# A change to a kernel

A Trainium2 kernel in raw Bass. Each change is traced through the code before it is run; then its result is given, and at the end why.

## The inputs

The reference program's inputs, by name, type and shape:

~~~text
x: float32 [1, 4096, 512]
ctx_1024: float32 [1, 3202, 512]
itok_BxS2_4_31999: int32 [1, 3202]
ctxb_2048x64: float32 [1, 3202, 64]
L0_xattn_A: float32 [64, 64]
L0_xattn_Bmat: float32 [512, 64]
L0_xattn_Cmat: float32 [64, 512]
L0_xattn_W_in: float32 [512, 512]
L0_xattn_b_in: float32 [512]
L0_xattn_W_qkv: float32 [1536, 512]
L0_xattn_b_qkv: float32 [1536]
L0_xattn_W_o: float32 [512, 512]
L0_xattn_b_o: float32 [512]
L0_xattn_W_prog: float32 [512, 64]
L0_xattn_b_prog: float32 [512]
L0_xattn_g1: float32 [512]
L0_xattn_beta1: float32 [512]
L0_xattn_g2: float32 [512]
L0_xattn_beta2: float32 [512]
~~~

## The kernel

This version passes the check below. Parts that the changes do not touch are left out, as marked.

~~~python
from contextlib import ExitStack
import concourse.bass as bass
from concourse import mybir
F32 = mybir.dt.float32
F32R = mybir.dt.float32r
I32 = mybir.dt.int32
ALU = mybir.AluOpType
ACT = mybir.ActivationFunctionType
AX_X = mybir.AxisListType.X
P = 128
T = 4096
KEYS = 3202
# ... lines 13 to 17 left out
HD = H // NH
SD = 64
EPS = 1e-5
SCALE = HD ** -0.5
GT = 2
GW = GT * P
X_G = T // GW
C_G = KPAD // GW
NG = X_G + C_G
# ... lines 27 to 29 left out
LN_SLOTS = 6
# ... lines 31 to 33 left out
BLOCKS = T // QB
# ... lines 35 to 41 left out
M_FIRST = NM + 2 * M_LEAD
def maxima_of(u, j):
    if u == 0:
        first, last = M_FIRST * j // NJ, M_FIRST * (j + 1) // NJ
    else:
        first = M_FIRST + 2 * (NJ * (u - 1) + j)
        last = first + 2
    return [(i // NM + 1, i % NM) for i in range(first, min(last, NM * (UNITS - 1)))]
def turn_step(u):
    return NJ - M_LEAD if u else NM * NJ // M_FIRST + 1
PAIR_ORDER = [2, 3, 0, 1]
K_PARTS = 4
A_TILES = [1, 5, 9, 13, 17, 21, 24]
B_TILES = [3, 7, 11, 15, 19]
P_TILES = [t for t in range(NT) if t not in A_TILES + B_TILES]
P_SUMS = len(P_TILES) + 1
PT_SLOTS = 6
def added(u, t):
    return u > 0 and t % 2 == 1
def tiles_added(u):
# ... lines 62 to 67 stand in the diff
    if value > 0:
        eng.wait_ge(sem, value)
def projected(n):
    return 4 * (n + 1) if n < X_G else 4 * X_G + 6 * (n + 1 - X_G)
def x_slot(n):
    return n % X_SLOTS if n < NG - 1 else (NG - 1 - 4) % X_SLOTS
def x_before(n):
    return n - X_SLOTS if n < NG - 1 else n - 4
def x_turn(n):
    return sum(x_slot(m) == x_slot(n) for m in range(n + 1))
def unit(w):
    return w % BLOCKS, PAIR_ORDER[w // BLOCKS]
def k_slot(w):
    return PAIRS - 2 + w // BLOCKS % 2
def p_sum(u, t):
    return P_SUMS * u + P_TILES.index(t) + 1
def a_sum(u, t):
    return 16 * ((len(A_TILES) + 1) * (u // 2) + A_TILES.index(t) + 1)
def b_sum(u, t):
    return 16 * (len(B_TILES) * u + B_TILES.index(t) + 1)
def build(nc, x, ctx, ctxb, w_qkv_t, w_o_t, w_in, bmat, w_prog_t, a_t, cmat, cols, bo_rows, b_prog, out):
    es = ExitStack()
    with es:
        base = -(-nc.sbuf_base // 32) * 32
        es.enter_context(nc.sbuf_tensor("arena", [P, 53200], F32))
        def at(name, shape, offset, dt=F32):
            return nc.alloc_sbuf_tensor_at(name, shape, dt, offset=base + 4 * offset)
        def sem(name):
            return es.enter_context(nc.semaphore(name))
# ... lines 97 to 100 left out
        o_scratch = nc.dram_tensor("o_scratch", [BLOCKS, 2, PAIRS, P, QB], F32).ap()
        VV = PAIRS * 2 * KPAD
        RR = VV + NT * H
# ... lines 104 to 113 left out
        n0 = at("n0", [P, 2, FC, GW], RR + 8192, F32R)
# ... lines 115 to 118 left out
        def q_stage(slot, lo):
            return kk[:, 1 + slot, lo, 0:FC * GW].rearrange("p (c k) -> p c k", c=FC)
# ... lines 121 to 149 left out
        ones = at("ones", [P, HD], RR + 12864)
        w_u = at("w_u", [P, FC, SD], RR + 12928)
        col = at("col", [P, 8, FC], RR + 13184)
        small = at("small", [P, 48], RR + 13216)
        stats = small[:, 0:12].rearrange("p (t s) -> p t s", t=GT)
        mv = small[:, 12:16].rearrange("p (t s) -> p t s", t=GT)
        ve = small[:, 16:18]
        yi = small[:, 18:20].bitcast(I32)
        ya = at("ya", [P, LN_SLOTS, GT], RR + 11776)
        yb = small[:, 24:26]
        nmr = at("nmr", [P, LN_SLOTS, GT], RR + 11792)
        cu = [small[0:SD, 30:31], small[SD:2 * SD, 30:31]]
        pad = small[:, 31:32]
        bqkv = small[:, 32:44].rearrange("p (w c) -> p w c", w=3)
        wo_raw = at("wo_raw", [P, FC, H], 10752)
        wo_hl = at("wo_hl", [P, 2, FC, H], 12800, F32R)
        og = at("og", [P, OG_SLOTS, 2, FC, GW], 6656, F32R)
        xb = at("xb", [P, 2, GT, H], 16896)
        bo = at("bo", [P, H], 18944)
# ... lines 169 to 175 stand in the diff
        s_all = at("s_all", [P, T], 6656)
        def x1(d):
            return x1_first[:, GT * d:GT * (d + 1)] if d < 10 else x1_last[:, GT * (d - 10):GT * (d - 9)]
        u_high = at("u_high", [P, T], RR)
        c1 = at("c1", [P, H], RR + 8192, F32R)
        c2 = at("c2", [P, H], RR + 8704, F32R)
        s1 = at("s1", [P, 2, GW], RR + 9216, F32R)
        s2 = at("s2", [P, 2, GW], RR + 9728, F32R)
        cb_sb = at("cb_sb", [P, NT, SD], RR + 4608)
        wp_sb = at("wp_sb", [SD, H], RR + 6272)
        bp = at("bp", [1, H], RR + 6784)
        cb_sum = at("cb_sum", [P, SD], RR + 7296)
        c_aug = at("c_aug", [SD + 1, H], RR + 7360)
        at_sb = at("at_sb", [P, SD], RR + 7872)
        mean = at("mean", [SD, 1], RR + 8000)
        flag_f = at("flag_f", [1, 2], RR + 8008)
        flag = at("flag", [1, 1], RR + 8016, I32)
# ... lines 193 to 203 stand in the diff
        ps = es.enter_context(nc.psum_tensor("ps", [P, 8, 512], F32))
        cols_loaded = sem("cols_loaded"); w_loaded = [sem("wq_loaded"), sem("wk_loaded"), sem("wv_loaded")]
        win_loaded = sem("win_loaded")
        consts = sem("consts"); ones_set = sem("ones_set")
        bias_mm = sem("bias_mm"); bias_ready = sem("bias_ready")
        wu_mm = sem("wu_mm"); wu_raw = sem("wu_raw"); cu_mm = sem("cu_mm"); wu_ready = sem("wu_ready")
        wq_hi = sem("wq_hi"); wq_lo = sem("wq_lo"); w_scaled = sem("w_scaled"); wkv_hi = sem("wkv_hi"); wkv_lo = sem("wkv_lo")
        xs_loaded = [sem(f"xs_loaded_{i}") for i in range(X_SLOTS)]
        ln_step = sem("ln_step"); ln_ready = sem("ln_ready"); normed = sem("normed"); turned = sem("turned")
        n_hi = sem("n_hi"); n_ready = sem("n_ready"); proj_done = sem("proj_done")
        q_hi = sem("q_hi"); q_ready = sem("q_ready"); q_stored = [sem("q_stored_0"), sem("q_stored_1")]
        k_stored = sem("k_stored"); k_loaded = sem("k_loaded")
        v_ready = sem("v_ready"); k_hi = sem("k_hi"); k_ready = sem("k_ready")
        qh_loaded = [sem(f"qh_loaded_{i}") for i in range(3)]; ql_loaded = [sem(f"ql_loaded_{i}") for i in range(2)]
        max_done = sem("max_done"); max_taken = sem("max_taken"); max_ready = sem("max_ready")
        max_turned = sem("max_turned"); shift_ready = sem("shift_ready")
        scored = sem("scored"); sh_stored = sem("sh_stored"); shb_loaded = sem("shb_loaded")
        shifted = sem("shifted"); exped = sem("exped"); pv_done = sem("pv_done")
        added_a = [sem("added_a_0"), sem("added_a_1")]; added_b = sem("added_b"); added_p = sem("added_p"); sum_spread = sem("sum_spread")
        den_taken = sem("den_taken"); den8_loaded = sem("den8_loaded"); rden_ready = sem("rden_ready")
        rden_stored = sem("rden_stored"); rdenb_loaded = sem("rdenb_loaded"); o_taken = sem("o_taken"); o_scaled = sem("o_scaled")
        o_hi = sem("o_hi"); o_lo = sem("o_lo"); o_stored = sem("o_stored")
        wo_loaded = sem("wo_loaded"); bo_loaded = sem("bo_loaded"); wo_hi = sem("wo_hi"); wo_lo = sem("wo_lo")
        bvb_ready = sem("bvb_ready"); bo_mm = sem("bo_mm"); bo_ready = sem("bo_ready")
        og_loaded = [sem(f"og_loaded_{i}") for i in range(OG_SLOTS)]; x2_loaded = [sem("x2_loaded_0"), sem("x2_loaded_1")]
        xb_ready = sem("xb_ready"); y_done = sem("y_done"); x1_ready = sem("x1_ready")
        ln2_ready = sem("ln2_ready"); normed2 = sem("normed2"); n2_turned = sem("n2_turned"); n2t_ready = sem("n2t_ready")
        u_done = sem("u_done"); u_ready = sem("u_ready")
        mod_loaded = sem("mod_loaded"); cb_summed = sem("cb_summed"); mean_mm = sem("mean_mm"); mean_ready = sem("mean_ready")
# ... lines 233 to 239 stand in the diff
        def halves(ap):
            return ap.rearrange("p (c k) -> p c k", c=2)
        def scan_halves():
            return ((h, slice(h * NCH // 2, (h + 1) * NCH // 2)) for h in (0, 1))
        @block.sync
        def _(sp):
            def load_xs(n):
                wait(sp, turned, 2 * (x_before(n) + 1))
                src = x.rearrange("(g t p) f -> g p t f", p=P, t=GT)[n] if n < X_G \
                    else ctx.rearrange("(g t p) f -> g p t f", p=P, t=GT)[n - X_G]
                sp.dma_start(xs(n)[:, :, :], src).then_inc(xs_loaded[x_slot(n)], 16)
            def store_q(n):
                sp.wait_ge(q_ready, FC * (n + 1))
                b, half = n // 2, n % 2
                for lo in (0, 1):
                    sp.dma_start(q_scratch[b, lo].rearrange("c p k -> p c k")[:, :, half * GW:(half + 1) * GW],
                                 q_stage(n % 2, lo).bitcast(F32)).then_inc(q_stored[n % 2], 16)
            def load_qh(w):
                b, p = unit(w)
# ... lines 259 to 262 left out
            def store_k(g):
                for p in (0, 1):
                    sp.wait_ge(k_ready, FC * g + (p + 1))
                    keys = slice(g * GW, (g + 1) * GW)
                    sp.dma_start(k_scratch[p][:, :, keys], kk[:, p, :, keys].bitcast(F32)).then_inc(k_stored, 16)
            def spread_shift(w):
# ... lines 269 to 271 left out
                wait(sp, shifted, tiles_added(w - 1))
# ... lines 273 to 278 left out
            def spread_rden(u):
# ... lines 280 to 282 left out
                wait(sp, o_scaled, u)
# ... lines 284 to 304 left out
            for n in range(X_SLOTS, NG):
                load_xs(n)
                if 0 <= n - X_SLOTS - 1 < X_G:
                    store_q(n - X_SLOTS - 1)
                if n == X_SLOTS + X_G + 1:
                    for half in (0, 1):
                        sp.wait_ge(q_stored[half], 32 * (X_G // 2))
                    load_qh(0)
                if n - X_SLOTS - 1 >= X_G:
                    store_k(n - X_SLOTS - 1 - X_G)
            for g in range(NG - X_SLOTS - 1 - X_G, C_G - 1):
# ... lines 316 to 325 left out
            def load_og(d):
                for lo in (0, 1):
                    src = o_scratch[d // 2, lo].rearrange("c p k -> p c k")[:, :, (d % 2) * GW:(d % 2 + 1) * GW]
                    sp.dma_start(og[:, d % OG_SLOTS, lo].bitcast(F32), src).then_inc(og_loaded[d % OG_SLOTS], 16)
# ... lines 330 to 333 left out
            for u in range(UNITS):
                wait(sp, scored, NT * u)
# ... lines 336 to 363 left out
            for d in range(2, X_G):
# ... lines 365 to 373 left out
                if d == 7:
# ... lines 375 to 378 left out
                    for half in (0, 1):
                        sp.dma_start(at_sb[half * SD:(half + 1) * SD, :], a_t).then_inc(mod_loaded, 16)
# ... lines 381 to 384 left out
            for d in range(X_G):
# ... lines 386 to 388 left out
            sp.wait_ge(stored, 16 * X_G)
        @block.gpsimd
        def _(pool):
# ... lines 392 to 395 left out
            nc.gpsimd.memset(ones[:, :], 1.0)
# ... lines 397 to 404 left out
            for w in (1, 2):
                pool.wait_ge(bias_mm, w + 1)
                for c in range(FC):
                    nc.gpsimd.tensor_scalar(w3[:, w, c], w3[:, w, c], g1[:, c:c + 1], None, ALU.mult)\
                        .then_inc(w_scaled, 1)
                for c in range(FC):
                    pool.wait_ge(wkv_hi, FC * (w - 1) + (c + 1))
                    nc.gpsimd.tensor_tensor(wkv[:, w - 1, 1, c], w3[:, w, c], wkv[:, w - 1, 0, c].bitcast(F32),
                                            ALU.subtract).then_inc(wkv_lo, 1)
# ... lines 414 to 417 left out
            def add_tile(u, t):
                n, acc = NT * u + t, accp[u % 2]
                pool.wait_ge(exped, n + 1)
                if t == 0:
                    wait(pool, added_a[u % 2], 16 * (len(A_TILES) + 1) * (u // 2))
                    nc.gpsimd.tensor_copy(acc[:, :], pt[n % PT_SLOTS][:, :]).then_inc(added_p, 1)
                else:
                    pool.wait_ge(added_p, p_sum(u, t) - 1)
                    nc.gpsimd.tensor_tensor(acc[:, :], acc[:, :], pt[n % PT_SLOTS][:, :], ALU.add).then_inc(added_p, 1)
            def send_a(u, t):
                n, acc = NT * u + t, acca[u % 2]
                pool.wait_ge(exped, n + 1)
                if t == A_TILES[0]:
                    wait(pool, sum_spread, u - 1)
                    nc.gpsimd.dma_start(acc[:, :], pt[n % PT_SLOTS][:, :]).then_inc(added_a[u % 2], 16)
                else:
                    pool.wait_ge(added_a[u % 2], a_sum(u, t) - 16)
                    nc.gpsimd.dma_start(acc[:, :], pt[n % PT_SLOTS][:, :], accum_op=ALU.add).then_inc(added_a[u % 2], 16)
            def send_b(u, t):
                n = NT * u + t
                pool.wait_ge(exped, n + 1)
                if t == B_TILES[0]:
                    wait(pool, added_p, P_SUMS * u)
                    nc.gpsimd.dma_start(accb[:, :], pt[n % PT_SLOTS][:, :]).then_inc(added_b, 16)
                else:
                    pool.wait_ge(added_b, b_sum(u, t) - 16)
                    nc.gpsimd.dma_start(accb[:, :], pt[n % PT_SLOTS][:, :], accum_op=ALU.add).then_inc(added_b, 16)
            def add_b(u):
# ... lines 446 to 448 left out
                nc.gpsimd.tensor_tensor(acc[:, :], acc[:, :], accb[:, :], ALU.add).then_inc(added_p, 1)
            def send_sum(u):
                pool.wait_ge(added_p, P_SUMS * (u + 1))
                pool.wait_ge(added_a[u % 2], a_sum(u, A_TILES[-1]))
                nc.gpsimd.dma_start(acca[u % 2][:, :], accp[u % 2][:, :], accum_op=ALU.add).then_inc(added_a[u % 2], 16)
            def scale_o(u):
                pool.wait_ge(rdenb_loaded, 32 * (u + 1))
                pool.wait_ge(o_taken, u + 1)
                nc.gpsimd.tensor_tensor(oraw[:, :], oraw[:, :], rdenb[:, :], ALU.mult).then_inc(o_scaled, 1)
            def low_o(u):
                pool.wait_ge(o_hi, u + 1)
                nc.gpsimd.tensor_tensor(ost[:, 1], oraw[:, :], ost[:, 0].bitcast(F32), ALU.subtract).then_inc(o_lo, 1)
            def add_bias(d):
                pool.wait_ge(x2_loaded[d % 2], 16 * (d // 2 + 1))
                for t in range(GT):
                    ins = nc.gpsimd.tensor_tensor(xb[:, d % 2, t], xb[:, d % 2, t], bo[:, :], ALU.add)
# ... lines 465 to 483 left out
            for d in range(2, X_G):
# ... lines 485 to 489 left out
            for d in range(X_G):
                pool.wait_ge(s_hi, d + 1)
                nc.gpsimd.tensor_tensor(s1[SD:2 * SD, d % 2], s_all[0:SD, d * GW:(d + 1) * GW],
                                        s1[0:SD, d % 2].bitcast(F32), ALU.subtract).then_inc(s_lo, 1)
        @block.scalar
        def _(act):
            def norm(n):
                act.wait_ge(ln_ready, n + 1)
                for t in range(GT):
                    ins = nc.scalar.activation(xs(n)[:, t], xs(n)[:, t], ACT.Identity,
                                               bias=nmr1[:, n // 2 % 2, n % 2 * GT + t:n % 2 * GT + t + 1],
                                               scale=ya1[:, n // 2 % 2, n % 2 * GT + t:n % 2 * GT + t + 1])
                ins.then_inc(normed, 1)
            def high_n(n):
                if n > 1:
                    act.wait_ge(proj_done, projected(n - 2))
                for k in (0, 1):
                    act.wait_ge(turned, 2 * n + (k + 1))
                    nc.scalar.activation(n_part(n % 2, 0)[:, 2 * k:2 * k + 2], halves(ps[:, k, :]), ACT.Copy)\
                        .then_inc(n_hi, 1)
            def high_q(n, chunks):
                wait(act, q_stored[n % 2], 32 * (n // 2))
                if n == 0:
                    act.wait_ge(bias_ready, 1)
                for c in chunks:
                    act.wait_ge(proj_done, projected(n - 1) + (c + 1))
                    nc.scalar.activation(q_stage(n % 2, 0)[:, c], ps[:, 2 + c, 0:GW], ACT.Identity,
                                         bias=bqkv[:, 0, c:c + 1]).then_inc(q_hi, 1)
            def take_v(g, t):
                act.wait_ge(proj_done, projected(X_G + g - 1) + (1, 4)[t])
                nc.scalar.activation(v[:, GT * g + t], ps[:, 7, :], ACT.Copy).then_inc(v_ready, 1)
            def high_k(g, c):
                act.wait_ge(proj_done, projected(X_G + g - 1) + (2, 3, 5, 6)[c])
                nc.scalar.activation(kk[:, c, 0, g * GW:(g + 1) * GW], ps[:, 2 + c % 3, 0:GW], ACT.Identity,
                                     bias=bqkv[:, 1, c:c + 1]).then_inc(k_hi, 1)
            act.wait_ge(cols_loaded, 16)
            act.wait_ge(w_loaded[0], 16)
            for c in range(FC):
                nc.scalar.activation(wq(0)[:, c], w3[:, 0, c], ACT.Identity, scale=g1[:, c:c + 1]).then_inc(wq_hi, 1)
# ... lines 529 to 531 left out
            for n in range(NG):
# ... lines 533 to 538 left out
                if n < X_G:
                    high_q(n, range(2 if n == 0 else 0, FC))
                    if 5 <= n < 13:
                        w, c = divmod(n - 5, FC)
                        act.wait_ge(w_scaled, n - 4)
                        nc.scalar.activation(wkv[:, w, 0, c], w3[:, w + 1, c], ACT.Copy).then_inc(wkv_hi, 1)
                else:
                    g = n - X_G
# ... lines 547 to 551 left out
                    if g == 0:
                        for half in (0, 1):
                            act.wait_ge(q_stored[half], 32 * (X_G // 2))
# ... lines 555 to 558 left out
            def shift(w):
# ... lines 560 to 562 left out
                nc.scalar.activation(sh[w % 2][0:HD + 1, :], ps[0:HD + 1, 7, :], ACT.Copy, scale=-1.0)\
                    .then_inc(shift_ready, 1)
            def exp_tile(u, t):
# ... lines 566 to 582 left out
                src = ps[:, b:b + 2, :].rearrange("p a k -> p (a k)")
                if t == NT - 1:
                    nc.scalar.activation(pt[n % PT_SLOTS][:, :], src, ACT.Exp, bias=pad[:, 0:1], scale=SCALE)\
                        .then_inc(exped, 1)
                else:
                    nc.scalar.activation(pt[n % PT_SLOTS][:, :], src, ACT.Exp, scale=SCALE).then_inc(exped, 1)
            def take_o(u):
                act.wait_ge(pv_done, NT * (u + 1))
                wait(act, o_lo, u)
                nc.scalar.activation(oraw[:, :], ps[:, 6, :], ACT.Copy).then_inc(o_taken, 1)
            def take_den(u):
                act.wait_ge(sum_spread, u + 1)
                wait(act, den8_loaded, 32 * u)
                nc.scalar.activation(den_sb[0:HD + 1, :], ps[0:HD + 1, 7, :], ACT.Copy).then_inc(den_taken, 1)
            def high_o(u):
                act.wait_ge(o_scaled, u + 1)
                wait(act, o_stored, 16 * u)
                nc.scalar.activation(ost[:, 0], oraw[:, :], ACT.Copy).then_inc(o_hi, 1)
            shift(0)
            for u in range(UNITS):
                for j in range(NJ):
# ... lines 604 to 611 left out
                    if j == turn_step(u) and u + 1 < UNITS:
                        shift(u + 1)
                    if u == UNITS - 2 and j in (3, 5, 7, 9):
                        c = (j - 3) // 2
                        act.wait_ge(wo_loaded, 16)
                        nc.scalar.activation(wo_hl[:, 0, c], wo_raw[:, c], ACT.Copy).then_inc(wo_hi, 1)
            take_o(UNITS - 1)
            def norm2(d):
                act.wait_ge(ln2_ready, d + 1)
                wait(act, n2_turned, 2 * d)
                for t in range(GT):
                    ins = nc.scalar.activation(xn[:, t], x1(d)[:, t], ACT.Identity,
                                               bias=nmr[:, d % LN_SLOTS, t:t + 1], scale=ya[:, d % LN_SLOTS, t:t + 1])
                ins.then_inc(normed2, 1)
            def take_n2(d):
                wait(act, u_done, d // 2)
                for k in (0, 1):
                    act.wait_ge(n2_turned, 2 * d + (k + 1))
                    nc.scalar.activation(nt[:, d % 2, 2 * k:2 * k + 2], halves(ps[:, 4 + k, :]), ACT.Copy)\
# ... lines 631 to 641 stand in the diff
                if d > 0 and d % 2 == 0:
                    take_u(d // 2 - 1)
                take_n2(d)
                if d == 0:
# ... lines 646 to 651 stand in the diff
                    for rows in (slice(0, SD), slice(SD, 2 * SD)):
# ... lines 653 to 678 stand in the diff
            def link(ins):
                steps[0] += 1
                ins.then_inc(ln_step, 1)
                dve.wait_ge(ln_step, steps[0])
            def inverse_root(mv_, ve_, yi_, yb_, y, mean_rows, out, done, count):
                link(nc.vector.tensor_scalar(ve_, mv_, EPS, None, ALU.add))
                link(nc.vector.tensor_scalar(yi_, ve_.bitcast(I32), 1, None, ALU.logical_shift_right))
                link(nc.vector.tensor_scalar(y.bitcast(I32), yi_, -1, 0x5F3759DF, ALU.mult, ALU.add))
                for _ in range(3):
                    link(nc.vector.tensor_tensor(yb_, y, y, ALU.mult))
                    link(nc.vector.scalar_tensor_tensor(out=yb_, in0=yb_, scalar=-0.5,
                                                        in1=ve_, op0=ALU.mult, op1=ALU.mult))
                    link(nc.vector.scalar_tensor_tensor(out=y, in0=yb_, scalar=1.5,
                                                        in1=y, op0=ALU.add, op1=ALU.mult))
                nc.vector.scalar_tensor_tensor(out=out, in0=mean_rows, scalar=-1.0, in1=y,
                                               op0=ALU.mult, op1=ALU.mult).then_inc(done, count)
            def norm_stats(n, last):
                a = n % 2 * GT
                dve.wait_ge(xs_loaded[x_slot(n)], 16 * x_turn(n))
# ... lines 698 to 701 left out
            def norm_scale(first, last):
                a, b = first % 2 * GT, last % 2 * GT + GT
                wait(dve, normed, first // 2 * 2 - 2)
# ... lines 705 to 710 left out
            def layernorm(slot, src, done):
                for t in range(GT):
                    ins = nc.vector.bn_stats(stats[:, t, :], src(t))
# ... lines 714 to 719 left out
            def low_n(n):
                for k in (0, 1):
                    dve.wait_ge(n_hi, 2 * n + (k + 1))
                    nc.vector.tensor_tensor(n_part(n % 2, 1)[:, 2 * k:2 * k + 2], halves(ps[:, k, :]),
                                            n_part(n % 2, 0)[:, 2 * k:2 * k + 2].bitcast(F32),
                                            ALU.subtract).then_inc(n_ready, 1)
            def low_q(n, chunks):
                for c in chunks:
                    dve.wait_ge(q_hi, FC * n + (c + 1))
                    nc.vector.scalar_tensor_tensor(out=q_stage(n % 2, 1)[:, c], in0=ps[:, 2 + c, 0:GW],
                                                   scalar=bqkv[:, 0, c:c + 1],
                                                   in1=q_stage(n % 2, 0)[:, c].bitcast(F32),
                                                   op0=ALU.add, op1=ALU.subtract).then_inc(q_ready, 1)
            def low_k(g):
                for c in range(FC):
                    dve.wait_ge(k_hi, FC * g + (c + 1))
                    nc.vector.scalar_tensor_tensor(out=kk[:, c, 1, g * GW:(g + 1) * GW], in0=ps[:, 2 + c % 3, 0:GW],
                                                   scalar=bqkv[:, 1, c:c + 1],
                                                   in1=kk[:, c, 0, g * GW:(g + 1) * GW].bitcast(F32),
                                                   op0=ALU.add, op1=ALU.subtract).then_inc(k_ready, 1)
            def take_max(w, m, i):
                if m == 0:
                    wait(dve, max_ready, w)
                dve.wait_ge(max_done, NM * w + (i + 1))
                src = ps[:, 5:7, :] if w == 0 else ps[:, 4:6, :]
                if m < NM - 2:
                    nc.vector.tensor_reduce(mx_part[:, m % QT, :, m // QT], src, AX_X, ALU.max).then_inc(max_taken, 1)
                else:
                    a = 2 * (m - (NM - 2))
                    nc.vector.tensor_reduce(mx_part[:, a:a + 2, :, 6].rearrange("p q h -> p h q"),
                                            src[:, :, 0:2 * TAIL_N].rearrange("p h (q k) -> p h q k", q=2),
                                            AX_X, ALU.max).then_inc(max_taken, 1)
            def row_max(w):
                dve.wait_ge(max_taken, NM * (w + 1))
                wait(dve, max_turned, w)
# ... lines 755 to 759 left out
            for c in range(FC):
                dve.wait_ge(wq_hi, c + 1)
                nc.vector.scalar_tensor_tensor(out=wq(1)[:, c], in0=w3[:, 0, c], scalar=g1[:, c:c + 1],
                                               in1=wq(0)[:, c].bitcast(F32), op0=ALU.mult, op1=ALU.subtract)\
# ... lines 764 to 766 left out
            nc.vector.tensor_tensor(bqkv[:, 0], ps[:, 7, 0:FC], bq, ALU.add).then_inc(bias_ready, 1)
# ... lines 768 to 770 left out
            for n in range(NG):
# ... lines 772 to 781 left out
                if n < X_G:
# ... lines 783 to 787 left out
                    if n == 4:
                        dve.wait_ge(cu_mm, 1)
                        for t in range(GT):
                            nc.vector.tensor_copy(cu[t], ps[0:SD, 6, 0:1])
                        nc.vector.tensor_tensor(w_u[:, :, :], w_u[:, :, :],
                                                g2.rearrange("p (c o) -> p c o", o=1).to_broadcast([P, FC, SD]),
                                                ALU.mult).then_inc(wu_ready, 1)
                    if n == 5:
                        dve.wait_ge(bias_mm, 3)
                        nc.vector.tensor_tensor(bqkv[:, 1:3], ps[:, 7, FC:3 * FC].rearrange("p (w c) -> p w c", w=2),
                                                col[:, 5:7, :], ALU.add).then_inc(bias_ready, 1)
                else:
                    g = n - X_G
# ... lines 801 to 808 left out
            def add_shift(u, t):
# ... lines 810 to 813 left out
                nc.vector.tensor_tensor(ps[:, b:b + 2, :], ps[:, b:b + 2, :], shb[u % 2][:, :, :], ALU.add)\
                    .then_inc(shifted, 1)
            def invert(u):
                dve.wait_ge(den8_loaded, 32 * (u + 1))
                wait(dve, rden_stored, 16 * u)
                nc.vector.reciprocal(rden8[:, :], den8[:, :]).then_inc(rden_ready, 1)
            def low_wo(c):
                dve.wait_ge(wo_hi, c + 1)
                nc.vector.tensor_tensor(wo_hl[:, 1, c], wo_raw[:, c], wo_hl[:, 0, c].bitcast(F32), ALU.subtract)\
                    .then_inc(wo_lo, 1)
            for u in range(UNITS):
                for j in range(NJ):
# ... lines 826 to 843 left out
                    if u == UNITS - 1 and j == 8:
                        dve.wait_ge(bo_mm, 1)
                        dve.wait_ge(bo_loaded, 16)
                        nc.vector.tensor_tensor(bo[:, :], ps[:, 4, :], bo[:, :], ALU.add).then_inc(bo_ready, 1)
            def add_x(d):
                dve.wait_ge(xb_ready, d + 1)
                for t in range(GT):
                    dve.wait_ge(y_done, GT * d + (t + 1))
                    nc.vector.tensor_tensor(x1(d)[:, t, :], ps[:, 2 + t, :], xb[:, d % 2, t], ALU.add)\
                        .then_inc(x1_ready, 1)
            def norm2_scale(d):
                dve.wait_ge(x1_ready, GT * (d + 1))
                wait(dve, normed2, d - LN_SLOTS + 1)
                layernorm(d % LN_SLOTS, lambda t: x1(d)[:, t, :], ln2_ready)
            add_x(0)
            for d in range(X_G):
                if d == 0:
                    add_x(1)
                if d > 1:
                    add_x(d)
                norm2_scale(d)
                if d == 7:
                    invert(UNITS - 1)
                if d == 11:
                    dve.wait_ge(o_scaled, UNITS)
                if d == 10:
                    dve.wait_ge(mod_loaded, 16 * 6)
                    nc.vector.memset(c2[SD:MOD_LO + 1].bitcast(F32), 0.0)
                    nc.vector.memset(s2[SD:MOD_LO + 1].bitcast(F32), 1.0).then_inc(c_cleared, 1)
                    nc.vector.tensor_reduce(cb_sum[:, :], cb_sb[:, :, :].rearrange("p t s -> p s t"), AX_X, ALU.add)\
                        .then_inc(cb_summed, 1)
                if d == 12:
# ... lines 876 to 881 stand in the diff
            dve.wait_ge(c_hi, 1)
# ... lines 883 to 904 stand in the diff
            nc.vector.tensor_scalar(flag[:, :], flag_f[:, 0:1], 0.0, None, ALU.is_le).then_inc(flag_ready, 1)
# ... lines 906 to 914 stand in the diff
                    nc.vector.tensor_tensor(x1(d)[:, t, :], ps[:, 4 + 2 * (d % 2) + t, :],
                                            x1(d)[:, t, :], ALU.add).then_inc(f_added, 1)
        @block.tensor
        def _(pe):
            mm = nc.tensor.matmul
            PASSES = [(k, a, b) for k in range(FC) for a, b in ((0, 0), (0, 1), (1, 0))]
            def turn(n):
                pe.wait_ge(normed, n + 1)
                wait(pe, n_ready, 2 * n)
                for c in range(FC):
                    for t in range(GT):
                        ins = nc.tensor.transpose(ps[:, c // 2, (c % 2) * GW + t * P:(c % 2) * GW + (t + 1) * P],
                                                  xs(n)[:, t, c * P:(c + 1) * P], ident[:, :])
                    if c % 2:
                        ins.then_inc(turned, 1)
            def bias(w, columns):
                pe.wait_ge(w_loaded[w], 16)
                for m in columns:
                    for k in range(FC):
                        ins = mm(ps[:, 7, FC * w + m:FC * w + m + 1], w3[:, w, k, m * P:(m + 1) * P], be1[:, k:k + 1],
# ... lines 935 to 937 left out
            def project_q(n, chunks):
                pe.wait_ge(n_ready, 2 * (n + 1))
                for c in chunks:
                    wait(pe, q_ready, FC * (n - 1) + (c + 1))
                    for i, (k, a, b) in enumerate(PASSES):
                        ins = mm(ps[:, 2 + c, 0:GW], wq(a)[:, k, c * P:(c + 1) * P], n_part(n % 2, b)[:, k],
                                 start=(i == 0), stop=(i == len(PASSES) - 1))
                    ins.then_inc(proj_done, 1)
            def project_v(n, t):
                g = n - X_G
                wait(pe, v_ready, GT * g + t)
                for i, (k, a, b) in enumerate(PASSES):
                    ins = mm(ps[:, 7, :], n_part(n % 2, a)[:, k, t * P:(t + 1) * P], wkv[:, 1, b, k],
                             start=(i == 0), stop=(i == len(PASSES) - 1))
                ins.then_inc(proj_done, 1)
            def project_k(n, c):
                g = n - X_G
                if g == 0 and c < 3:
                    pe.wait_ge(q_ready, FC * (X_G - 1) + (c + 1))
                wait(pe, k_ready, FC * g + 1 if c == 3 else FC * (g - 1) + (4, 2, 3)[c])
                for i, (k, a, b) in enumerate(PASSES):
                    ins = mm(ps[:, 2 + c % 3, 0:GW], wkv[:, 0, a, k, c * P:(c + 1) * P], n_part(n % 2, b)[:, k],
                             start=(i == 0), stop=(i == len(PASSES) - 1))
                ins.then_inc(proj_done, 1)
            def maxima(w, m, i):
                wait(pe, max_taken, NM * w + i)
# ... lines 964 to 968 left out
                for h in (0, 1):
                    r = slice(HD * h, HD * (h + 1))
                    bank = 5 + h if w == 0 else 4 + h
                    if m < NM - 2:
                        a = QB * (m // QT)
                        ins = mm(ps[:, bank, :], q[r, (m % QT) * P:(m % QT + 1) * P], kk[r, p, 0, a:a + QB],
                                 start=True, stop=True)
                    else:
                        for i in (0, 1):
                            qt = 2 * (m - (NM - 2)) + i
                            ins = mm(ps[:, bank, i * TAIL_N:(i + 1) * TAIL_N], q[r, qt * P:(qt + 1) * P],
                                     kk[r, p, 0, TAIL:KEYS], start=True, stop=True)
                ins.then_inc(max_done, 1)
            def turn_max(w):
                pe.wait_ge(max_ready, w + 1)
                wait(pe, den_taken, w - 1)
# ... lines 985 to 989 left out
            bias(0, range(3))
            turn(0)
            bias(0, range(3, FC))
            for n in range(NG):
                if 1 < n < NG - 1:
                    turn(n + 1)
                if n < X_G:
# ... lines 997 to 1004 left out
                    if n == 1:
                        pe.wait_ge(win_loaded, 32)
                        for m in range(FC):
                            for k in range(FC):
                                ins = mm(ps[:, 6, m * SD:(m + 1) * SD], win_sb[:, k, m * P:(m + 1) * P], b_sb[:, k, :],
                                         start=(k == 0), stop=(k == FC - 1))
                        ins.then_inc(wu_mm, 1)
                    if n == 2:
                        pe.wait_ge(bias_ready, 1)
                        bias(1, range(FC))
                        bias(2, range(FC))
                    if n == 3:
                        pe.wait_ge(wu_raw, 1)
                        for k in range(FC):
                            mm(ps[0:SD, 6, 0:1], b_sb[:, k, :], bin_[:, k:k + 1], start=(k == 0), stop=False)
                        for k in range(FC):
                            ins = mm(ps[0:SD, 6, 0:1], w_u[:, k, :], be2[:, k:k + 1], start=False, stop=(k == FC - 1))
                        ins.then_inc(cu_mm, 1)
                else:
                    g = n - X_G
# ... lines 1025 to 1032 left out
                    if g >= 2:
                        wait(pe, k_ready, FC * (2 * ((g - 2) // 2) + 1) + PAIR_ORDER[0] + 1)
# ... lines 1035 to 1049 left out
            def open_tile(u, t):
# ... lines 1051 to 1053 left out
                wait(pe, exped, NT * u + t - 1)
            def shift_scores(u, t, first):
                if t == 0:
                    pe.wait_ge(shift_ready, u + 1)
                for h, r in enumerate(rows):
                    ins = mm(ps[:, 2 * (t % 2) + h, :], ones_row[r, :], sh[u % 2][r, :], start=first, stop=not first)
                if not first:
                    ins.then_inc(scored, 1)
            def scores(u, t, first, last):
                p, b, key = k_slot(u), 2 * (t % 2), slice(t * P, (t + 1) * P)
                for h, r in enumerate(rows):
                    mm(ps[:, b + h, :], kk[r, p, 0, key], qh[u % 3][r, :], start=first, stop=False)
                for h, r in enumerate(rows):
                    mm(ps[:, b + h, :], kk[r, p, 1, key], qh[u % 3][r, :], start=False, stop=False)
                for h, r in enumerate(rows):
                    ins = mm(ps[:, b + h, :], kk[r, p, 0, key], ql[u % 2][r, :], start=False, stop=last)
# ... lines 1070 to 1079 left out
            def pv(u, t):
                n, p = NT * u + t, unit(u)[1]
                if t == 0:
                    wait(pe, o_taken, u)
                pe.wait_ge(exped, n + 1)
                for h in (0, 1):
                    f = P * p + HD * h
                    ins = mm(ps[HD * h:HD * (h + 1), 6, :], v[:, t, f:f + HD], pt[n % PT_SLOTS][:, h * QB:(h + 1) * QB],
                             start=(t == 0), stop=(t == NT - 1))
                ins.then_inc(pv_done, 1)
            def spread_sum(u):
# ... lines 1091 to 1093 left out
                for h in (0, 1):
                    ins = mm(ps[HD * h:HD * (h + 1), 7, :], ones[:, :], acca[u % 2][:, h * QB:(h + 1) * QB], start=True, stop=True)
                ins.then_inc(sum_spread, 1)
            def bias_o():
# ... lines 1098 to 1100 left out
                for k in range(FC):
                    ins = mm(ps[:, 4, :], bvb[:, k, :], wo_raw[:, k, :], start=(k == 0), stop=(k == FC - 1))
# ... lines 1103 to 1138 left out
            def project(d, t):
                pe.wait_ge(og_loaded[d % OG_SLOTS], 32 * (d // OG_SLOTS + 1))
                wait(pe, x1_ready, GT * (d - 1) + (t + 1))
                rows = slice(t * P, (t + 1) * P)
                for i, (k, a, b) in enumerate(PASSES):
                    ins = mm(ps[:, 2 + t, :], og[:, d % OG_SLOTS, a, k, rows], wo_hl[:, b, k],
                             start=(i == 0), stop=(i == len(PASSES) - 1))
                ins.then_inc(y_done, 1)
            def turn2(d):
                pe.wait_ge(normed2, d + 1)
                wait(pe, n2t_ready, 2 * d)
                for c in range(FC):
                    for t in range(GT):
                        ins = nc.tensor.transpose(ps[:, 4 + c // 2, (c % 2) * GW + t * P:(c % 2) * GW + (t + 1) * P],
                                                  xn[:, t, c * P:(c + 1) * P], ident[:, :])
                    if c % 2:
                        ins.then_inc(n2_turned, 1)
            def finish(i):
                pe.wait_ge(n2t_ready, 4 * (i + 1))
                wait(pe, u_ready, i)
                if i == 0:
                    pe.wait_ge(o_taken, UNITS)
                for k in range(FC):
                    for a in (0, 1):
                        ins = mm(ps[SD * a:SD * (a + 1), 6, 0:GW], w_u[:, k, :], nt[:, a, k],
# ... lines 1164 to 1168 left out
                project(d, 0)
                project(d, 1)
            for d in range(X_G):
                if d + AHEAD < X_G:
                    project(d + AHEAD, 0)
                if d > 0 and d % 2 == 0:
                    finish(d // 2 - 1)
                if d + AHEAD < X_G:
                    project(d + AHEAD, 1)
                turn2(d)
                if d == 0:
                    spread_sum(UNITS - 1)
                if d == 6:
                    pe.wait_ge(cb_summed, 1)
                    pe.wait_ge(den_taken, UNITS)
                    mm(ps[0:SD, 7, 0:1], cb_sum[:, :], ones[:, 0:1], start=True, stop=True).then_inc(mean_mm, 1)
                if d == 8:
                    pe.wait_ge(mean_ready, 1)
                    mm(ps[0:1, 7, :], mean[:, :], wp_sb[:, :], start=True, stop=True).then_inc(mod_mm, 1)
# ... lines 1188 to 1210 stand in the diff
                for t in range(GT):
                    wait(pe, f_added, GT * (d - 2) + (t + 1))
                    b = 4 + 2 * (d % 2) + t
                    mm(ps[:, b, :], s1[:, d % 2, t * P:(t + 1) * P], c1[:, :], start=True, stop=False)
                    mm(ps[:, b, :], s2[0:MOD_LO + 1, d % 2, t * P:(t + 1) * P], c2[0:MOD_LO + 1, :], start=False, stop=True)\
                        .then_inc(f_done, 1)
def kernel(**inputs):
    import numpy as np
    import concourse.bacc as bacc
    from concourse.bass_utils import run_bass_kernel_spmd
    g = {k.replace("L0_xattn_", ""): np.asarray(a) for k, a in inputs.items()}
    def column(a):
        return a.reshape(FC, P).T
    def padded(a):
        return np.concatenate([a, np.zeros((KPAD - KEYS, a.shape[1]), a.dtype)], axis=0)
    b_q, b_k, b_v = g["b_qkv"].reshape(3, H)
    arrays = {
        "x": g["x"].reshape(T, H),
        "ctx": padded(g["ctx_1024"].reshape(KEYS, H)),
# ... lines 1230 to 1234 left out
        "w_prog_t": g["W_prog"].T,
        "a_t": g["A"].T,
# ... lines 1237 to 1246 left out
    out = nc.dram_tensor("out", [T, H], F32, kind="ExternalOutput").ap()
    build(nc, *args, out)
    r = run_bass_kernel_spmd(nc, [arrays], core_ids=[0])
    return r.results[0]["out"].reshape(1, T, H)
~~~

## The check

Each version is built for the chip and then run in the instruction-level simulator with its race detector on. The run must end, and the outputs must be finite and agree with the reference within bounds. A version can fail by a data race, a semaphore race, a deadlock, NaN or inf, wrong values, a read of memory that it has not written, or a refusal by the build. The simulator fills memory that was never written with NaN and refuses most reads of bytes that still belong to an earlier tile.

## Change 1, to the kernel above

~~~diff
--- before.py
+++ after.py
@@ -62,6 +62,9 @@
     return NJ * max(u - 1, 0)
 LCH = 16
 NCH = T // LCH
+WARM = 12
+SCAN_FROM = LCH - WARM
+SCAN_TO = 2 * LCH - 1
 TOL2 = 2.0 ** -38
 MOD_LO = 96
 def wait(eng, sem, value):
@@ -169,7 +172,8 @@
         bvb = at("bvb", [P, FC, P], 19456)
         x1_first = at("x1_first", [P, 10 * GT, H], 19968)
         x1_last = at("x1_last", [P, 6 * GT, H], 0)
-        su = at("su", [P, T + LCH], 30208)
+        su = at("su", [P, T], 30208)
+        su_seq = at("su_seq", [P, T], 10752)
         nt = at("nt", [P, 2, FC, GW], 34320)
         xn = at("xn", [P, GT, H], 36368)
         work = at("work", [P, 1024], 37392)
@@ -193,11 +197,13 @@
         u_low, v_all = su[0:SD, 0:T], su[SD:2 * SD, 0:T]
         end1 = work[SD:2 * SD, 0:NCH]
         diff = work[SD:2 * SD, NCH:2 * NCH]
-        ends2 = work[0:SD, 512:512 + NCH]
-        excess = work[0:SD, 768:768 + NCH]
-        uv_steps = su[:, 0:T].rearrange("p (c k) -> p k c", k=LCH)
-        v_steps = v_all.rearrange("p (c k) -> p k c", k=LCH)
-        v_next = su[SD:2 * SD, LCH:T + LCH].rearrange("p (c k) -> p k c", k=LCH)
+        ends = work[0:SD, 512:512 + NCH]
+        bound = work[0:SD, 768:768 + NCH]
+        excess = xn[0:SD, 0, 0:NCH]
+        u_tokens = u_low.rearrange("p (k c) -> p c k", c=NCH)
+        uv_steps = su[:, :].rearrange("p (k c) -> p k c", c=NCH)
+        v_steps = v_all.rearrange("p (k c) -> p k c", c=NCH)
+        v_seq = su_seq[SD:2 * SD, :]
         u_steps = u_high[SD:2 * SD, :].rearrange("p (c k) -> p k c", k=LCH)
         s_steps = s_all[0:SD, :].rearrange("p (c k) -> p k c", k=LCH)
         g1, be1, g2, be2, bq, bk, bv_, bin_ = (col[:, i, :] for i in range(8))
@@ -233,7 +239,7 @@
         mod_mm = sem("mod_mm"); mod_ready = sem("mod_ready")
         c_cleared = sem("c_cleared"); c_hi = sem("c_hi"); c_ready = sem("c_ready")
         z_done = sem("z_done"); silu_done = sem("silu_done"); st_ready = sem("st_ready")
-        cmp_step = sem("cmp_step"); sums_done = sem("sums_done"); flag_ready = sem("flag_ready"); tick = sem("tick")
+        v_cleared = sem("v_cleared"); v_started = sem("v_started"); seq_set = sem("seq_set"); seq_hi = sem("seq_hi"); seq_lo = sem("seq_lo"); cmp_step = sem("cmp_step"); sums_done = sem("sums_done"); flag_ready = sem("flag_ready"); tick = sem("tick")
         seq_z = sem("seq_z"); seq_silu = sem("seq_silu"); seq_st = sem("seq_st")
         s_hi = sem("s_hi"); s_lo = sem("s_lo"); f_done = sem("f_done"); f_added = sem("f_added"); stored = sem("stored")
         block = es.enter_context(nc.Block())
@@ -631,11 +637,12 @@
                         .then_inc(n2t_ready, 1)
             def take_u(i):
                 act.wait_ge(u_done, i + 1)
-                for out_ in (u_low, u_high[SD:2 * SD]):
-                    for a in (0, 1):
-                        col0 = (2 * i + a) * GW
-                        ins = nc.scalar.activation(out_[:, col0:col0 + GW], ps[SD * a:SD * (a + 1), 6, 0:GW], ACT.Identity,
-                                                   bias=cu[a])
+                for a in (0, 1):
+                    d = 2 * i + a
+                    src = ps[SD * a:SD * (a + 1), 6, 0:GW]
+                    nc.scalar.activation(u_tokens[:, d * GW // LCH:(d + 1) * GW // LCH, :],
+                                         src.rearrange("p (c k) -> p c k", k=LCH), ACT.Identity, bias=cu[a])
+                    ins = nc.scalar.activation(u_high[SD:2 * SD, d * GW:(d + 1) * GW], src, ACT.Identity, bias=cu[a])
                 ins.then_inc(u_ready, 1)
             for d in range(X_G):
                 norm2(d)
@@ -646,6 +653,9 @@
                     take_den(UNITS - 1)
                 if d == 5:
                     high_o(UNITS - 1)
+                if d == 12:
+                    act.wait_ge(v_cleared, 1)
+                    nc.scalar.activation(v_steps[:, SCAN_FROM, :], v_steps[:, 0, :], ACT.Silu).then_inc(v_started, 1)
                 if d == 13:
                     act.wait_ge(mod_ready, 1)
                     act.wait_ge(c_cleared, 1)
@@ -653,26 +663,38 @@
                         nc.scalar.activation(c1[rows, :], c_aug[0:SD, :], ACT.Copy)
                     nc.scalar.activation(c2[SD:SD + 1, :], c_aug[SD:SD + 1, :], ACT.Copy).then_inc(c_hi, 1)
             take_u(X_G // 2 - 1)
-            for k in range(2 * LCH - 1):
-                if k == 2 * LCH - 2:
-                    act.wait_ge(cmp_step, 1)
+            for k in range(SCAN_FROM, SCAN_TO):
+                if k == SCAN_TO - 1:
+                    act.wait_ge(cmp_step, 2)
                 for h, c in scan_halves():
-                    act.wait_ge(z_done, 2 * k + (h + 1))
-                    out_ = v_next[:, 0, c] if k == LCH - 1 else v_steps[:, (k + 1) % LCH, c]
-                    nc.scalar.activation(out_, ps[0:SD, h, 0:NCH // 2], ACT.Silu).then_inc(silu_done, 1)
+                    act.wait_ge(z_done, 2 * (k - SCAN_FROM) + (h + 1))
+                    z = ps[0:SD, h, 0:NCH // 2]
+                    if k == LCH - 1:
+                        n = min(c.stop + 1, NCH) - (c.start + 1)
+                        nc.scalar.activation(v_steps[:, 0, c.start + 1:c.start + 1 + n], z[:, 0:n], ACT.Silu).then_inc(silu_done, 1)
+                    else:
+                        nc.scalar.activation(v_steps[:, (k + 1) % LCH, c], z, ACT.Silu).then_inc(silu_done, 1)
+            def high_s(d):
+                src = s_all[0:SD, d * GW:(d + 1) * GW]
+                nc.scalar.activation(s1[0:SD, d % 2], src, ACT.Copy)
+                return nc.scalar.activation(s2[0:SD, d % 2], src, ACT.Copy)
+            act.wait_ge(st_ready, LCH)
+            for d in (0, 1):
+                high_s(d).then_inc(s_hi, 1)
             act.wait_ge(flag_ready, 1)
             good = act.value_load(flag[0:1, 0:1], min_val=0, max_val=1)
             with act.If(good == 0):
+                nc.scalar.activation(su_seq[0:SD, :], u_high[SD:2 * SD, :], ACT.Copy).then_inc(seq_set, 1)
                 with act.Fori(0, T - 1) as n:
                     act.wait_ge(seq_z, n + 1)
-                    nc.scalar.activation(v_all[:, bass.ds(n + 1, 1)], ps[0:SD, 0, 0:1], ACT.Silu).then_inc(seq_silu, 1)
+                    nc.scalar.activation(v_seq[:, bass.ds(n + 1, 1)], ps[0:SD, 0, 0:1], ACT.Silu).then_inc(seq_silu, 1)
                 act.wait_ge(seq_st, 1)
-            act.wait_ge(st_ready, 1 + LCH)
-            for d in range(X_G):
-                wait(act, f_done, GT * (d - 1))
-                src = s_all[0:SD, d * GW:(d + 1) * GW]
-                nc.scalar.activation(s1[0:SD, d % 2], src, ACT.Copy)
-                nc.scalar.activation(s2[0:SD, d % 2], src, ACT.Copy).then_inc(s_hi, 1)
+                act.wait_ge(s_lo, 2)
+                for d in (0, 1):
+                    high_s(d).then_inc(seq_hi, 1)
+            for d in range(2, X_G):
+                act.wait_ge(f_done, GT * (d - 1))
+                high_s(d).then_inc(s_hi, 1)
         @block.vector
         def _(dve):
             steps = [0]
@@ -876,6 +898,8 @@
                     dve.wait_ge(mean_mm, 1)
                     nc.vector.tensor_scalar(mean[:, :], ps[0:SD, 7, 0:1], 1.0 / KEYS, None, ALU.mult)\
                         .then_inc(mean_ready, 1)
+                if d == 12:
+                    nc.vector.memset(v_steps[:, 0, :], 0.0).then_inc(v_cleared, 1)
                 if d == 14:
                     dve.wait_ge(mod_mm, 1)
                     nc.vector.tensor_tensor(c_aug[SD:SD + 1, :], ps[0:1, 7, :], bp[:, :], ALU.add).then_inc(mod_ready, 1)
@@ -883,22 +907,19 @@
             nc.vector.tensor_tensor(c2[0:SD], c_aug[0:SD, :], c1[0:SD].bitcast(F32), ALU.subtract)
             nc.vector.tensor_tensor(c2[MOD_LO:MOD_LO + 1], c_aug[SD:SD + 1, :], c2[SD:SD + 1].bitcast(F32),
                                     ALU.subtract).then_inc(c_ready, 1)
-            dve.wait_ge(u_ready, X_G // 2)
-            nc.vector.memset(v_steps[:, 0, :], 0.0).then_inc(st_ready, 1)
-            dve.wait_ge(silu_done, 2 * (LCH - 1))
+            dve.wait_ge(silu_done, 2 * (WARM - 1))
             nc.vector.tensor_copy(end1, v_steps[:, LCH - 1, :]).then_inc(cmp_step, 1)
+            nc.vector.tensor_tensor(ends, v_steps[:, LCH - 1, :], u_steps[:, LCH - 1, :], ALU.add).then_inc(cmp_step, 1)
+            dve.wait_ge(cmp_step, 2)
+            nc.vector.scalar_tensor_tensor(out=bound, in0=ends, scalar=-TOL2, in1=ends,
+                                           op0=ALU.mult, op1=ALU.mult).then_inc(cmp_step, 1)
             for k in range(LCH):
-                dve.wait_ge(silu_done, 2 * (LCH + k))
+                dve.wait_ge(silu_done, 2 * (WARM + k))
+                if k == LCH - 1:
+                    nc.vector.tensor_tensor(diff, v_steps[:, k, :], end1, ALU.subtract).then_inc(cmp_step, 1)
                 nc.vector.tensor_tensor(s_steps[:, k, :], v_steps[:, k, :], u_steps[:, k, :], ALU.add).then_inc(st_ready, 1)
-            nc.vector.tensor_tensor(diff, v_steps[:, LCH - 1, :], end1, ALU.subtract).then_inc(cmp_step, 1)
-            dve.wait_ge(st_ready, 1 + LCH)
-            ends = s_steps[:, LCH - 1, :]
-            nc.vector.tensor_tensor(ends2, ends, ends, ALU.mult).then_inc(cmp_step, 1)
-            dve.wait_ge(cmp_step, 3)
+            dve.wait_ge(cmp_step, 4)
             nc.vector.tensor_tensor(excess, diff, diff, ALU.mult).then_inc(cmp_step, 1)
-            dve.wait_ge(cmp_step, 4)
-            nc.vector.scalar_tensor_tensor(out=excess, in0=ends2, scalar=-TOL2, in1=excess,
-                                           op0=ALU.mult, op1=ALU.add).then_inc(cmp_step, 1)
             dve.wait_ge(sums_done, 1)
             nc.vector.tensor_reduce(flag_f[:, 0:1], ps[0:1, 2, 0:NCH], AX_X, ALU.max).then_inc(cmp_step, 1)
             dve.wait_ge(cmp_step, 6)
@@ -906,9 +927,15 @@
             dve.wait_ge(flag_ready, 1)
             good = dve.value_load(flag[0:1, 0:1], min_val=0, max_val=1)
             with dve.If(good == 0):
+                nc.vector.memset(v_seq[:, 0:1], 0.0).then_inc(seq_set, 1)
                 dve.wait_ge(seq_silu, T - 1)
-                nc.vector.tensor_tensor(s_all[0:SD, :], v_all, u_high[SD:2 * SD, :], ALU.add).then_inc(seq_st, 1)
+                dve.wait_ge(s_lo, 2)
+                nc.vector.tensor_tensor(s_all[0:SD, :], v_seq, u_high[SD:2 * SD, :], ALU.add).then_inc(seq_st, 1)
                 dve.wait_ge(seq_st, 1)
+                for d in (0, 1):
+                    dve.wait_ge(seq_hi, d + 1)
+                    nc.vector.tensor_tensor(s1[SD:2 * SD, d], s_all[0:SD, d * GW:(d + 1) * GW],
+                                            s1[0:SD, d].bitcast(F32), ALU.subtract).then_inc(seq_lo, 1)
             for d in range(X_G):
                 for t in range(GT):
                     dve.wait_ge(f_done, GT * d + (t + 1))
@@ -1188,23 +1215,28 @@
             finish(X_G // 2 - 1)
             pe.wait_ge(mod_loaded, 16 * 6)
             pe.wait_ge(u_ready, X_G // 2)
-            pe.wait_ge(st_ready, 1)
-            for k in range(2 * LCH - 1):
+            pe.wait_ge(v_started, 1)
+            for k in range(SCAN_FROM, SCAN_TO):
                 for h, c in scan_halves():
-                    wait(pe, silu_done, 2 * (k - 1) + (h + 1))
+                    wait(pe, silu_done, 2 * (k - 1 - SCAN_FROM) + (h + 1))
                     mm(ps[0:SD, h, 0:NCH // 2], at_sb[:, :], uv_steps[:, k % LCH, c], start=True, stop=True)\
                         .then_inc(z_done, 1)
+            pe.wait_ge(cmp_step, 3)
+            mm(ps[0:1, 2, 0:NCH], ones[0:SD, 0:1], bound, start=True, stop=False)
             pe.wait_ge(cmp_step, 5)
-            mm(ps[0:1, 2, 0:NCH], ones[0:SD, 0:1], excess, start=True, stop=True).then_inc(sums_done, 1)
+            pe.wait_ge(cmp_step, 3)
+            mm(ps[0:1, 2, 0:NCH], ones[0:SD, 0:1], excess, start=False, stop=True).then_inc(sums_done, 1)
             pe.wait_ge(flag_ready, 1)
             good = pe.value_load(flag[0:1, 0:1], min_val=0, max_val=1)
             with pe.If(good == 0):
-                mm(ps[0:SD, 0, 0:1], at_sb[:, :], su[:, 0:1], start=True, stop=True).then_inc(seq_z, 1)
+                pe.wait_ge(seq_set, 2)
+                mm(ps[0:SD, 0, 0:1], at_sb[:, :], su_seq[:, 0:1], start=True, stop=True).then_inc(seq_z, 1)
                 with pe.Fori(1, T - 1) as n:
                     pe.wait_ge(seq_silu, n)
                     pe.sem_inc(tick, 1)
-                    mm(ps[0:SD, 0, 0:1], at_sb[:, :], su[:, bass.ds(n, 1)], start=True, stop=True)\
+                    mm(ps[0:SD, 0, 0:1], at_sb[:, :], su_seq[:, bass.ds(n, 1)], start=True, stop=True)\
                         .then_inc(seq_z, 1)
+                pe.wait_ge(seq_lo, 2)
             pe.wait_ge(c_ready, 1)
             for d in range(X_G):
                 pe.wait_ge(s_lo, d + 1)
~~~

### Trace

1. The hunks in order.
 - Constants: WARM=12, SCAN_FROM=16-12=4, SCAN_TO=31.
 - Buffers: `su` shrinks to T columns, and `su_seq` is added at 10752.
 - Views: `ends` and `bound` in `work`, `excess` in `xn`. `u_tokens`, `uv_steps` and `v_steps` become step-major (column k*256+c). `v_next` goes.
 - Semaphores: v_cleared, v_started, seq_set, seq_hi, seq_lo.
 - Scalar: `take_u` writes two layouts, d==12 gets a Silu start, the scan is shortened, `high_s(0)` and `high_s(1)` move before the flag, and the fallback is rewritten.
 - Vector: memset at d==12, new comparison chain, fallback redoes d=0,1.
 - Tensor: shortened scan, bank 2 sum in two matmuls, fallback on `su_seq`.

2. Space. `su` spans 30208..34304, and `nt` starts at 34320. `su_seq` spans 10752..14848, over `wo_raw` (10752..12800) and the start of `wo_hl`. `s_all` ends at 6656+4096=10752 and `xb` starts at 16896, so neither overlaps. `x1_last` ends at 6144. Last readers of `wo_hl` are the `project` matmuls. `su_seq` is written only after flag_ready, which follows x1_ready through the vector engine. Closed.

3. Layout. Token 16c+j must sit at column 256j+c. `u_tokens` is [64, 256, 16] with element (c,k) at 256k+c. For d=0 the slice is chunks 0..15, for d=15 it is 240..255, and the source is viewed [64,16,16] as (c,k). Shapes agree. `uv_steps[:, k, c]` reads u on rows 0..63 and v on rows 64..127 at the same column. `u_steps` and `s_steps` keep token order on `u_high` and `s_all`, as the additions need. All 4096 columns of u are written by eight `take_u` calls, and u_ready reaches 8, incremented by the last of four activations on a strict FIFO engine.

4. Start at d==12. The memset clears su[64:128, 0:256]. Could attention's last reads of this area still run? The vector engine has already passed `dve.wait_ge(o_scaled, UNITS)` at d==11, which stands behind o_taken and hence pv_done. Ordered. Scalar waits v_cleared, reads step 0, writes Silu(0)=0 into step 4. Tensor waits u_ready 8 and v_started 1 before k=4. Does the wait at scalar's d==12 form a cycle? The vector memset needs ln work for d=12, `normed2` at 12-5=7 and mean_mm from tensor's d==6. None needs scalar beyond d=12. No cycle.

5. Scan, first trips. k=4: waits are -1 and 0, hence none; z_done becomes 1, 2. Scalar waits 1, 2 and writes step 5; silu_done 1, 2. k=5: tensor waits 1, 2. Banks 0 and 1 are each rewritten only after their silu read.

6. Scan, wrap. k=15: scalar waits z_done 23, 24. Half 0: n=min(129,256)-1=128, columns 1..128. Half 1: n=256-129=127, columns 129..255. Column 0 keeps the memset zero. Question: k=16 half 1 reads column 128, written by half 0. Its wait is 2*(15-4)+2=24, so both halves are in. Half 0 waits 23 and reads 0..127, which half 0 and the memset cover. No reader of step 0 is in flight at this write: tensor began at 4, and scalar's own read of step 0 preceded v_started.

7. Scan, last. k=19 rewrites step 4 after z_done of k=19, long past k=4's read. k=30 rewrites step 15, which the vector engine reads for `end1` and `ends`; `act.wait_ge(cmp_step, 2)` guards exactly that. Total silu_done is 27*2=54.

8. Vector chain. Wait 22 = eleven trips k=4..14, so step 15 is written. `end1` gives cmp_step 1, `ends` 2, wait 2, `bound` 3. Sum k=0 waits 24 (trip 15), k=15 waits 54 (trip 30). `diff` gives 4, `excess` waits 4 and gives 5, reduce 6. The removed u_ready wait is covered by silu_done, since scalar issued those after `take_u`. Input pairs start at 64 and 64, or 0 and 0; outputs elsewhere are only partition offsets. No pair starts in different quadrants.

9. `excess` in `xn`: last reader is turn2(15), whose n2_turned scalar awaited before any silu of the scan. Safe.

10. Bank 2. Tensor waits cmp_step 3, writes with start=True, then waits 5 and 3 and adds with start=False. The second wait for 3 is redundant: a bigger count already arrived, and only the vector engine increments. The PSUM page of the Trainium skill has the first matmul clear the bank's bits and the next one accumulate where the bits are set. Nothing else writes bank 2 between. Its earlier readers, `add_x`, precede cmp_step on the vector queue. The reduce waits sums_done. The sum is |diff|² - TOL2·|ends|², the old measure with ends from the first pass.

11. Too short a warm-up? An unconverged chunk makes the maximum positive, flag 0, and the fallback computes serially. Convergence itself cannot be computed from the page, so the fallback must also be right.

12. Early `high_s`. `act.wait_ge(st_ready, LCH)` with 16 increments, the memset no longer counting: all sums done. s_hi reaches 2, then d=2..15 bring 16. d=2 waits f_done 2, which is both matmul groups of d=0. `s2` rows from 64 on are the vector engine's; scalar writes only rows 0..63.

13. Fallback. seq_set gets one from scalar and one from vector; tensor waits 2. Column n is read after seq_silu n; scalar writes n+1 after seq_z n+1, through 4095. Could GpSimd still be reading old `s_all`? Vector waits s_lo 2 before rewriting it, and GpSimd cannot start d=2 until s_hi 3. Scalar then waits seq_st and s_lo 2, rewrites s1/s2 low rows, seq_hi 1, 2; vector writes s1 high rows, seq_lo 2; tensor waits that. Stale s_lo 1, 2 therefore cannot release tensor too early. No circular wait appears: vector waits seq_hi only after giving seq_st.

14. Legality. `s1` subtraction reads both inputs at partition 0 and writes at 64, as GpSimd's does. The column-128 spill is a plain slice. No leftover use of `v_next`, `ends2` or old `su` width shows in the changed code.

15. Weighing. Both branches trace through with consistent counts and data. The riskiest new access is the k=15 write shifted by one chunk across the half boundary; tensor's wait for silu_done 24 closes it. The remaining doubt is a long serial fallback if twelve steps do not converge. The forecast is a pass.

Verdict before the run: it passes the check (chance of passing: 88 in 100).

### Result

The version passed the check.

## Why change 1 passed

A near version failed with a data race:

~~~text
RaceCondition: Single-core race (core 0)
WRITE(su_109) without proper synchronization with prior op READ(su_109) which is DVE instruction #2114, but this WRITE is only synchronized with DVE instructions through #2113.
Prior Instruction I-12901 : DVE TensorTensor out=[dt.float32@work_113_set+512:[[1024, 64], [1, 256]]] in=[dt.float32@su_109_set+265984:[[4096, 64], [1, 256]], dt.float32@u_high_115_set+262159:[[4096, 64], [16, 256]]] op=AluOpType.add  update:S[cmp_step]++1
[cut]
~~~

From that version to this one:

~~~diff
--- before.py
+++ after.py
@@ -666,5 +666,5 @@
             for k in range(SCAN_FROM, SCAN_TO):
                 if k == SCAN_TO - 1:
-                    act.wait_ge(cmp_step, 1)
+                    act.wait_ge(cmp_step, 2)
                 for h, c in scan_halves():
                     act.wait_ge(z_done, 2 * (k - SCAN_FROM) + (h + 1))
~~~

The place where the near version broke is step 15 of `v_steps`. The vector engine now reads it twice early on: `tensor_copy(end1, v_steps[:, LCH - 1, :])`, then the new add into `ends`. Each increments `cmp_step`, giving 1 and 2. The scalar engine's last trip, k=30, rewrites the same bytes, since (30+1)%16=15. `act.wait_ge(cmp_step, 2)` makes that write wait for both reads.

The near version waited for 1, which only the copy had to meet. Its message names a DVE add reading `su_109` at 265984 = 64·4096 + 15·256, which is row 64, step 15. The add writes `work` and carries `cmp_step++1`, so it is the `ends` add. The message says that the write is synchronized through #2113 while the reader is #2114; #2113 is likely the `end1` copy. The message, as cut here, does not show the writer, but the changed wait stands in front of the k=30 Silu. The tensor engine's waits on `silu_done` do not order that read either.

The rule comes from the code's counts and the message: an overwrite must be ordered after the last read on the other engine, here by a wait that reaches that read's increment.

On a chip. No chip run of this version is shown, and a pass in the simulator leaves that open.

The trace in hindsight. The forecast was right. Step 7 decided it: it places the rewrite of step 15 at k=30, names both readers and quotes the guard `act.wait_ge(cmp_step, 2)`. Step 8 supplies the counts, `end1` 1 and `ends` 2. Recounted, 11 trips give 22, 27 trips give 54, and the k=15 lengths are 128 and 127. Step 15 ranks the shifted k=15 write as riskiest; the near version failed at the access of step 7. The pass settles the orders on the path that ran. No output shows whether the fallback of steps 11 and 13 was taken, so its correctness rests on the trace alone.

To carry over. When a change adds a second read of a buffer that another engine later overwrites, recount the overwriter's wait: it must cover the last read, not only the first.
